# A change to a kernel

A Trainium2 kernel in raw Bass. Each change is traced through the code before it is run; then its result is given, and at the end why.

## The inputs

From the reference program:

~~~python
kernel_name = 'mk_vit_tower_cls_d1_tok_img1024_r4_ad4f4f'
~~~

The reference program's inputs, by name, type and shape:

~~~text
x: float32 [32, 64, 256, 4]
cls_tok: float32 [1, 1, 256]
L0_tok_Wq_w: float32 [64, 64]
L0_tok_Wq_b: float32 [64]
L0_tok_Wk_w: float32 [64, 64]
L0_tok_Wk_b: float32 [64]
L0_tok_Wv_w: float32 [64, 64]
L0_tok_Wv_b: float32 [64]
L0_tok_w_bias: float32 [256, 256]
L0_tok_out_w: float32 [256, 256]
L0_tok_out_b: float32 [256]
L0_tok_ln_g: float32 [256]
L0_tok_ln_b: float32 [256]
L0_tok_local_mask: bool [256, 256]
L0_attn_basis_q: float32 [32, 256]
L0_attn_phase_q: float32 [256, 32]
L0_attn_amp_q: float32 [256, 32]
L0_attn_basis_k: float32 [32, 256]
L0_attn_phase_k: float32 [256, 32]
L0_attn_amp_k: float32 [256, 32]
L0_attn_basis_v: float32 [32, 256]
L0_attn_phase_v: float32 [256, 32]
L0_attn_amp_v: float32 [256, 32]
L0_attn_basis_o: float32 [32, 256]
L0_attn_phase_o: float32 [256, 32]
L0_attn_amp_o: float32 [256, 32]
L0_ffn_w12: float32 [8, 512, 256]
L0_ffn_w3: float32 [8, 256, 256]
L0_ffn_shared_w1: float32 [1024, 256]
L0_ffn_shared_w2: float32 [1024, 256]
L0_ffn_shared_w3: float32 [256, 1024]
L0_ffn_router_w: float32 [8, 256]
L0_ffn_expert_bias: float32 [8]
~~~

## The kernel

This version passes the check below. Parts that the changes do not touch are left out, as marked.

~~~python
from contextlib import ExitStack
import numpy as np
import concourse.bass as bass
from concourse import mybir
F32 = mybir.dt.float32
F32R = mybir.dt.float32r
U8 = mybir.dt.uint8
ALU = mybir.AluOpType
ACT = mybir.ActivationFunctionType
AX_X = mybir.AxisListType.X
B, C, L, H = 32, 64, 256, 4
D = C * H
P = 128
LT = L // P
FT = D // P
NH, HD, HARM = 16, 16, 32
SLOT = 32
G = NH * SLOT // P
HPG = NH // G
HPF = P // HD
SLOT2 = 64
STACKED = 3 * HD
G2 = NH * SLOT2 // P
NP = L + 2
N = L + 1
CLS = L
NE = 8
# ... lines 28 to 32 left out
TWO_PI_2 = float(np.float32(0.0019350051879882812))
TWO_PI_3 = float(2 * np.pi - TWO_PI_1 - TWO_PI_2)
ROUND = 12582912.0
def build(nc, a, out):
    with ExitStack() as whole:
        def sem(name):
            return whole.enter_context(nc.semaphore(name))
# ... lines 40 to 42 left out
        eye = whole.enter_context(nc.sbuf_tensor("eye", [P, P], F32))
        mhalf = whole.enter_context(nc.sbuf_tensor("mhalf", [P, 2], F32))
        ps = whole.enter_context(nc.psum_tensor("ps", [P, 8, 512], F32))
        with ExitStack() as ctx:
            stage_a(nc, ctx, sem, a, hscr, mv3, rs3, eye, mhalf, ps)
        with ExitStack() as ctx:
            stage_b(nc, ctx, sem, a, out, hscr, mv3, rs3, eye, ps)
def stage_a(nc, ctx, sem, a, hscr, mv3, rs3, eye, mhalf, ps):
    def sb(name, shape, dt=F32):
        return ctx.enter_context(nc.sbuf_tensor(name, shape, dt))
    U = 4
    pT = sb("pT", [P, NH, LT, N])
    spare = pT[:].rearrange("p h t l -> p (h t l)")
    at = [0]
    def temp(*shape):
        at[0] += int(np.prod(shape))
        assert at[0] <= NH * LT * N
        names = "abc"[:len(shape)]
        return spare[:, at[0] - int(np.prod(shape)):at[0]].rearrange(
            "p (%s) -> p %s" % (" ".join(names), " ".join(names)), **dict(zip(names, shape)))
# ... lines 63 to 75 left out
    oner = sb("oner", [2 * SLOT, P], F32R)
# ... lines 77 to 84 left out
    W = sb("W", [P, D])
    Wz = sb("Wz", [3 * HARM, 3, D])
    eyer = sb("eyer", [P, P], F32R)
    vbdm = sb("vbdm", [NH, D])
# ... lines 89 to 105 left out
    z = sb("z", [P, LT, D])
    st = sb("st", [P, LT, 6])
    mv = sb("mv", [P, LT, 2])
    rs = sb("rs", [P, LT])
    st2 = sb("st2", [P, LT, 6])
    mv2 = sb("mv2", [P, LT, 2])
    rs2 = sb("rs2", [P, LT])
    mneg = sb("mneg", [P, LT])
    nb = sb("nb", [P, LT])
    nb2 = sb("nb2", [P, LT])
# ... lines 116 to 127 stand in the diff
    negc_ok = sem("negc_ok")
    negc = sb("negc", [NH, 1])
    vbds = sb("vbds", [STACKED, NH, SLOT], F32R)
    vbd = temp(NH, SLOT)[0:NH]
    vbh = temp(NH, SLOT)[0:NH].bitcast(F32R)
    wo3 = temp(D)
    wos = sb("wos", [3 * HARM, D], F32R)
    va = [sb("va%d" % p, [P, LT, NH, SLOT]) for p in range(2)]
    mx = sb("mx", [P, LT, NH])
    pcs = [sb("pcs%d" % p, [STACKED, NP], F32R) for p in range(2)]
    pce = sb("pce", [NH, NP])
    pcl = sb("pcl", [NH, NP], F32R)
    pcr = [sb("pcr%d" % p, [NH, N]) for p in range(2)]
    og = sb("og", [P, G, N])
# ... lines 142 to 146 left out
    (c_load, c_set, d_step, half_ok, mask_ok, wb_ok, ew_ok, arg_ok, cos_ok, w_ok, clsvar_ok, clsrs_ok, clsz_ok, clsT_ps,
     clsT_ok, clsr_ps, clsr_ok, clsqkv_ps, spread_ok) = (
        sem(x) for x in ("c_load", "c_set", "d_step", "half_ok", "mask_ok", "wb_ok", "ew_ok", "arg_ok", "cos_ok", "w_ok",
                         "clsvar_ok", "clsrs_ok", "clsz_ok", "clsT_ps", "clsT_ok", "clsr_ps", "clsr_ok", "clsqkv_ps",
                         "spread_ok"))
    x_in, h2_out, cls_in = sem("x_in"), sem("h2_out"), sem("cls_in")
    xround_ok, xsp_ok, mixw_ok = sem("xround_ok"), sem("xsp_ok"), sem("mixw_ok")
    q_ps, kv_ps, ek_ok, tq_ok, ekv_ok, sum_ps = (sem(x) for x in ("q_ps", "kv_ps", "ek_ok", "tq_ok", "ekv_ok", "sum_ps"))
    y_step, y_ok, h_ps, ln1, hn_ok, h_st, ln2, z_ok, zt_ps, zt_ok = (
        sem(x) for x in ("y_step", "y_ok", "h_ps", "ln1", "hn_ok", "h_st", "ln2", "z_ok", "zt_ps", "zt_ok"))
    p1, p2, hg_ok = sem("p1"), sem("p2"), sem("hg_ok")
    root1, root2 = sem("root1"), sem("root2")
    pce_ok, pch_ok, pcl_ok, pcs_in = sem("pce_ok"), sem("pch_ok"), sem("pcl_ok"), sem("pcs_in")
# ... lines 160 to 167 stand in the diff
    s_ps, s_ok, pv_ps, og_ok, ot_ps, rc_ok, on_ok, onT_ps, onT_ok, ro_ps, ro_ok, o_ps, h2_ok, ln3, clso_ok = (
        sem(x) for x in ("s_ps", "s_ok", "pv_ps", "og_ok", "ot_ps", "rc_ok", "on_ok", "onT_ps", "onT_ok",
                         "ro_ps", "ro_ok", "o_ps", "h2_ok", "ln3", "clso_ok"))
    loads = [(wkv, a["wkv"]), (wq, a["wq"]), (idn, a["idn"]), (brow, a["brow"]), (bq, a["bq"]), (wbT, a["wbT"]), (mskT, a["mskT"]),
             (outw, a["outw"]), (lng, a["lng"]), (lnb, a["lnb"]), (basT, a["basT"]), (basoT, a["basoT"]),
             (phs, a["phs"]), (amp, a["amp"]), (bdm, a["bdm"]),
             (vbdm, a["vbdm"]), (eye, a["eye"]), (clsr, a["clsr"])]
    LOADED = 16 * len(loads)
    def bank(n, w=512):
        return ps[:, n, 0:w]
    def later(i):
        return not isinstance(i, int) or i > 0
    SN = LT * NH
    PAIRS = LT * G2
    MXN = PAIRS + 2
    VALUES_AT = (6, 9, 12)
    MX_AT = [2, 2, 1, 2, 2, 1, 0, 0, 0, 1, 2, 1, 2, 0, 0, 0]
    mx_upto = [sum(MX_AT[:n]) for n in range(NH + 1)]
# ... lines 186 to 191 stand in the diff
        for b in range(-3, 1):
            step(b, b % U)
        with eng.Fori(0, rounds) as i:
            for p in range(1, U + 1):
                step(U * i + p, p % U)
        for b in range(U * rounds + 1, B + 1):
            step(b, b % U)
    block = ctx.enter_context(nc.Block())
    @block.sync
    def _(sp):
        for k in range(2):
            sp.dma_start(xs[k * C:(k + 1) * C, :],
                         a["x"][0:1].rearrange("n c l h -> (n c) (l h)")).then_inc(x_in, 16)
# ... lines 205 to 214 stand in the diff
        sp.wait_ge(vb_ok, 2)
# ... lines 216 to 231 stand in the diff
                    sp.wait_ge(xsp_ok, b + 4)
# ... lines 233 to 248 stand in the diff
                sp.dma_start(pcs[(p + 1) % 2][2 * HD:3 * HD, :].bitcast(F32), pcs[(p + 1) % 2][0:HD, :].bitcast(F32)).then_inc(pcs_in, 16)
                sp.wait_ge(pcl_ok, b + 2)
                sp.dma_start(pcs[(p + 1) % 2][HD:2 * HD, :].bitcast(F32), pcl[:].bitcast(F32)).then_inc(pcs_in, 16)
        steps_of(sp, step, B // U - 2)
        sp.wait_ge(zt_ps, B)
        sp.dma_start(z[:, 0, :], a["cls32"]).then_inc(cls_in, 16)
        sp.wait_ge(h2_ok, B + 1)
        sp.dma_start(hscr[B], h2[:]).then_inc(h2_out, 16)
        sp.wait_ge(h2_out, 16 * (B + 2))
    @block.tensor
    def _(pe):
        def mixer_q(j, p):
            pe.wait_ge(xsp_ok, j + 1)
            if later(j):
                pe.wait_ge(lo_ok, 2 * j)
# ... lines 264 to 269 left out
        def mixer_kv(j, p, t):
            if t == 1:
                pe.wait_ge(tq_ok, j + 1)
            pe.matmul(ps[:, 3 - t, :], oner[:], browr[:, 0:H * 2 * C], start=True, stop=False, skip_group_check=True)
# ... lines 274 to 287 left out
        def mixer_out(j, p, t):
# ... lines 289 to 291 left out
            pe.matmul(o, oner[:], browr[:, H * 2 * C:], start=True, stop=False, skip_group_check=True)
# ... lines 293 to 300 left out
        def turn(j):
            pe.wait_ge(z_ok, j + 1)
            for f in range(FT):
                for t in range(LT):
                    last = pe.transpose(ps[:, 2, f * L + t * P:f * L + (t + 1) * P], z[:, t, f * P:(f + 1) * P], eye[:])
# ... lines 306 to 311 left out
        def heads_qk(j, n):
            if n == 0:
                pe.wait_ge(r_ok, j + 1)
                if later(j):
                    pe.wait_ge(v_ok, j)
            else:
                pe.wait_ge(lo_ok, 2 * j + 1)
            for f in range(FT):
                last = pe.matmul(ps[:, 2 + f, 0:NP], Wz[:, n, f * P:(f + 1) * P], rT[:], start=True, stop=True)
            last.then_inc(qk_ps, 1)
        def heads_v(m):
            for t in range(LT):
                last = pe.matmul(ps[:, 2, t * D:(t + 1) * D], rT[:, t * P:(t + 1) * P], Wz[:, 2, :], start=True, stop=True)
            last.then_inc(v_ps, 1)
        def cls_tiles(m, p, n):
            pe.wait_ge(lo_ok, 2 * m + 2)
            if later(m):
                pe.wait_ge(negm_ok, m)
            hi, lo = ((khi, klo), (qhi, qlo))[n]
            mm = [(x, y, f) for x, y in ((bdh, hi), (bdh, lo), (bdl, hi)) for f in range(FT)]
            for i, (x, y, f) in enumerate(mm):
# ... lines 333 to 366 stand in the diff
                if later(b):
                    pe.wait_ge(h2_ok, b)
                pe.wait_ge(pcs_in, 32 * b + 32)
                pe.wait_ge(v_ok, b + 1)
            else:
                pe.wait_ge(og_ok, b * G + g)
            pe.matmul(ps[:, 7, 0:NP], vbds[:, g * HPG:(g + 1) * HPG, :].rearrange("p h s -> p (h s)"), pcs[p % 2][:],
                      start=True, stop=False, skip_group_check=True)
            for j in range(HPG):
                h = g * HPG + j
                for t in range(LT):
                    last = pe.matmul(ps[SLOT * j:SLOT * (j + 1), 7, 0:N], va[p % 2][:, t, h, :], pT[:, h, t, :],
                                     start=False, stop=(t == LT - 1), skip_group_check=True)
            last.then_inc(pv_ps, 1)
        def turn_values(b, t):
# ... lines 382 to 385 left out
            for g in range(G):
                last = pe.transpose(ps[:, 7, g * P:(g + 1) * P], og[:, g, t * P:(t + 1) * P], eye[:])
            last.then_inc(ot_ps, 1)
        def turn_back(b):
            pe.wait_ge(on_ok, b * LT + LT)
            for f in range(FT):
                for t in range(LT):
                    last = pe.transpose(ps[:, 7, f * L + t * P:f * L + (t + 1) * P], on[:, t, f * P:(f + 1) * P], eye[:])
# ... lines 394 to 411 left out
        for f in range(FT):
            last = pe.matmul(ps[0:3 * HARM, 5, 16:17], basT[:, f, :], zT[:, f, CLS:N], start=(f == 0), stop=(f == FT - 1))
# ... lines 414 to 416 left out
        for n in range(2):
            for f in range(FT):
                pe.matmul(ps[:, 4, n * FT + f:n * FT + f + 1], Wz[:, n, f * P:(f + 1) * P], rT[:, CLS:N], start=True,
                          stop=True)
        pe.matmul(ps[0:NH, 3, 0:D], rbc[:], Wz[:, 2, :], start=True,
                  stop=True).then_inc(clsqkv_ps, 1)
        def step(b, p):
            for n in range(NH):
                todo = list(range(mx_upto[n], mx_upto[n + 1])) if has(b + 1) else []
# ... lines 426 to 432 stand in the diff
                    heads_qk(b + 2, 0)
                if len(todo) > 1:
                    maxima(b + 1, p + 1, todo[1])
                if has(b - 1):
                    if n == 0:
                        values(b - 1, p - 1, G - 1)
                    if n in (1, 2):
                        turn_values(b - 1, n - 1)
                    if n == 3:
# ... lines 442 to 446 left out
                if has(b) and n in VALUES_AT:
                    values(b, p, VALUES_AT.index(n))
                if has(b + 1):
                    if n == 1:
                        if has(b + 2):
# ... lines 452 to 455 left out
                if has(b + 2):
# ... lines 457 to 462 left out
                if has(b + 3):
                    if n == 4:
                        mixer_q(b + 3, p + 3)
                    if n in (5, 6):
                        mixer_kv(b + 3, p + 3, n - 5)
                    if n in (7, 8):
                        mixer_sum(b + 3, n - 7)
                    if n in (10, 11):
                        mixer_out(b + 3, p + 3, n - 10)
# ... lines 472 to 478 stand in the diff
        pe.wait_ge(clso_ok, B + 1)
        for g in range(G):
            last = pe.transpose(ps[0:B, 3, g * P:(g + 1) * P], clso[:, g, :], eye[:])
        last.then_inc(ot_ps, 1)
        pe.wait_ge(on_ok, LT * B + 1)
        for f in range(FT):
            last = pe.transpose(ps[:, 5, f * B:(f + 1) * B], on[0:B, 0, f * P:(f + 1) * P], eye[0:B, 0:B])
        last.then_inc(onT_ps, 1)
        pe.wait_ge(onT_ok, B + 1)
# ... lines 488 to 494 left out
    def _(act):
        def mixer_gate(j):
            act.wait_ge(q_ps, j + 1)
            act.activation(tq[:].rearrange("p f l -> p (f l)"), bank(2), ACT.Tanh, bias=bqh[:], scale=0.5).then_inc(tq_ok, 1)
        def mixer_exp(j, t):
            act.wait_ge(kv_ps, 2 * j + t + 1)
            kv = bank(3 - t).rearrange("p (h w) -> p h w", h=H)
            act.activation(ek[:, t, :].rearrange("p (h w) -> p h w", h=H), kv[:, :, 0:C], ACT.Exp).then_inc(ek_ok, 1)
        def turned(j):
            act.wait_ge(zt_ps, j + 1)
# ... lines 505 to 510 stand in the diff
            act.wait_ge(s_ps, b * SN + n + 1)
            act.activation(pT[:, h, t, :], ps[:, 4 + n % 3, 0:N], ACT.Exp, scale=HD ** -0.5).then_inc(s_ok, 1)
        def take_group(b, g):
            act.wait_ge(pv_ps, b * G + g + 1)
            if g == 0:
                act.wait_ge(clso_ok, b + 1)
            act.activation(og[:, g, :], ps[:, 7, 0:N], ACT.Copy).then_inc(og_ok, 1)
        def mixer_norm(b, p):
            act.wait_ge(p1, b + 1)
            if not isinstance(b, int) or b >= U:
                act.wait_ge(h2_ok, b - U + 1)
            for t in range(LT):
                act.activation(hres[p % U][:, t, :], ps[:, 3, t * D:(t + 1) * D], ACT.Identity, bias=nb[:, t:t + 1],
                               scale=rs[:, t:t + 1]).then_inc(hn_ok, 1)
        def attn_norm(b, p):
            act.wait_ge(p2, b + 1)
            for t in range(LT):
                last = act.activation(z[:, t, :], hres[p % U][:, t, :], ACT.Identity, bias=nb2[:, t:t + 1],
                                      scale=rs2[:, t:t + 1])
            last.then_inc(z_ok, 1)
        def step(b, p):
            for n in range(NH):
                if n == 0 and has(b + 2):
                    attn_norm(b + 2, p + 2)
                if has(b):
                    exps(b, 2 * n)
                    exps(b, 2 * n + 1)
                if n == 1 and has(b + 2):
                    turned(b + 2)
                if n == 2 and has(b + 2):
                    high(b + 2, p + 2, 0)
                if has(b - 1):
# ... lines 543 to 550 left out
                if has(b) and n in VALUES_AT:
                    take_group(b, VALUES_AT.index(n))
                if has(b + 1):
                    if n == 1:
                        act.wait_ge(v_ps, b + 2)
                        act.activation(va[(p + 1) % 2][:, :, :, 0:HD],
# ... lines 557 to 560 left out
                    if n == 15:
                        act.wait_ge(pcr_ok, b + 2)
                        if has(b):
                            act.wait_ge(pcl_ok, b + 1)
                        act.activation(pce[:, 0:N], pcr[(p + 1) % 2][:], ACT.Exp, scale=HD ** -0.5).then_inc(pce_ok, 1)
                        act.wait_ge(pce_ok, b + 2)
                        act.activation(pcs[(p + 1) % 2][0:HD, :], pce[:], ACT.Copy).then_inc(pch_ok, 1)
                if has(b + 2):
# ... lines 569 to 573 left out
                if has(b + 3):
# ... lines 575 to 585 left out
        act.activation(zT[:, :, CLS:N], ps[:, 6, 0:FT].rearrange("p (f o) -> p f o", o=1), ACT.Copy).then_inc(clsT_ok, 1)
        act.wait_ge(clsr_ps, 1)
        act.activation(rT[:, CLS:NP], ps[0:3 * HARM, 5, 16:17].broadcast_to([3 * HARM, 2]), ACT.Copy).then_inc(clsr_ok, 1)
# ... lines 589 to 594 left out
    def _(dve):
# ... lines 596 to 623 left out
        def attn_stats(b, p):
            dve.wait_ge(h_st, b + 1)
            for t in range(LT):
                dve.bn_stats(st2[:, t, :], hres[p % U][:, t, :]).then_inc(ln2, 1)
# ... lines 628 to 636 left out
        def low(j, p, n):
            dve.wait_ge(hi_ok, 2 * j + n + 1)
            hi, lo = ((qhi, qlo), (khi, klo))[n]
            dve.tensor_tensor(lo[p % 2][:], ps[:, 2:4, 0:NP], hi[p % 2][:], ALU.subtract).then_inc(lo_ok, 1)
        def cls_tiles(m, p):
            dve.wait_ge(mx_ps, m * MXN + 1)
            dve.tensor_reduce(negc[:], ps[0:NH, 0, 0:N], AX_X, ALU.max, negate=True).then_inc(negc_ok, 1)
            dve.wait_ge(negc_ok, m + 1)
            dve.tensor_copy(negr[p % 2][0:NH, CLS:N], negc[:]).then_inc(mx_ok, 1)
            dve.wait_ge(mx_ps, m * MXN + 2)
            if later(m - 1):
                dve.wait_ge(pce_ok, m - 1)
# ... lines 649 to 656 stand in the diff
            dve.reciprocal(rc[:, t * NH:(t + 1) * NH], o[:, :, HD]).then_inc(rc_ok, 1)
            dve.wait_ge(rc_ok, b * LT + t + 1)
            dve.tensor_tensor(on[:, t, :].rearrange("p (h d) -> p h d", d=HD), o[:, :, 0:HD],
                              rc[:, t * NH:(t + 1) * NH].rearrange("p (x o) -> p x o", o=1).broadcast_to([P, NH, HD]),
                              ALU.mult).then_inc(on_ok, 1)
            if t == LT - 1:
                dve.tensor_copy(clso[:, :, bass.ds(b, 1)], og[:, :, CLS:N]).then_inc(clso_ok, 1)
        def residual(b, p):
            dve.wait_ge(o_ps, b + 1)
            dve.wait_ge(h2_out, 16 * b + 16)
            flat = lambda t: t[:].rearrange("p t d -> p (t d)")
            dve.tensor_tensor(flat(h2), bank(7), flat(hres[p % U]), ALU.add).then_inc(h2_ok, 1)
# ... lines 669 to 679 left out
        def step(b, p):
            for n in range(NH):
                if has(b + 1):
                    for i in range(mx_upto[n], mx_upto[n + 1]):
                        maxima(b + 1, i)
                if has(b + 2) and n == 4:
                    low(b + 2, p + 2, 1)
                if has(b - 1):
# ... lines 688 to 695 left out
                if has(b + 2) and n == 2:
                    low(b + 2, p + 2, 0)
                if has(b + 2) and n == 15:
                    cls_tiles(b + 2, p + 2)
                if has(b + 3):
# ... lines 701 to 707 left out
                        mixer_stats(b + 3)
                    if n == 14:
                        attn_stats(b + 3, p + 3)
        dve.memset(oner[:].bitcast(F32), 1.0)
        dve.memset(h2[:], 0.0)
        dve.memset(mh65[:], -0.5)
        dve.memset(mhalf[:], -0.5).then_inc(half_ok, 1)
        dve.memset(clso[:], 0.0).then_inc(clso_ok, 1)
        dve.memset(Wz[:], 0.0)
        dve.memset(one1[:], 1.0)
# ... lines 718 to 723 stand in the diff
        dve.memset(va[0][:], 0.0)
        dve.memset(va[1][:], 0.0).then_inc(d_step, 1)
        dve.wait_ge(d_step, 1)
        dve.memset(va[0][:, :, :, HD:HD + 1], 1.0)
        dve.memset(va[1][:, :, :, HD:HD + 1], 1.0).then_inc(c_set, 1)
        dve.wait_ge(c_load, LOADED)
        steps = [1]
        def chain(ins):
            steps[0] += 1
            ins.then_inc(d_step, 1)
            dve.wait_ge(d_step, steps[0])
        dve.tensor_copy(mskf[:], mskT[:]).then_inc(mask_ok, 1)
        chain(dve.tensor_scalar(tn[:], phs[:], 1.0 / (2 * np.pi), ROUND, ALU.mult, ALU.add))
        chain(dve.tensor_scalar(tr[:], tn[:], ROUND, None, ALU.subtract))
        chain(dve.scalar_tensor_tensor(out=tn[:], in0=tr[:], scalar=-TWO_PI_1, in1=phs[:], op0=ALU.mult, op1=ALU.add))
        chain(dve.scalar_tensor_tensor(out=W[:], in0=tr[:], scalar=-TWO_PI_2, in1=tn[:], op0=ALU.mult, op1=ALU.add))
        chain(dve.scalar_tensor_tensor(out=tn[:], in0=tr[:], scalar=-TWO_PI_3, in1=W[:], op0=ALU.mult, op1=ALU.add))
        chain(dve.scalar_tensor_tensor(out=W[:], in0=tn[:], scalar=-1.0, in1=tn[:], op0=ALU.mult, op1=ALU.max))
        dve.tensor_scalar(tn[:], W[:], -1.0, float(np.pi / 2), ALU.mult, ALU.add).then_inc(arg_ok, 1)
        chain(dve.bn_stats(clsst[:], clsr[:]))
        chain(dve.bn_aggr(clsmv[:], clsst[:]))
        dve.tensor_scalar(clsrs[:], clsmv[:, 1:2], EPS, None, ALU.add).then_inc(clsvar_ok, 1)
        dve.wait_ge(clsrs_ok, 1)
        dve.tensor_scalar(clsz[:], clsr[:], clsmv[:, 0:1], clsrs[:], ALU.subtract, ALU.mult).then_inc(clsz_ok, 1)
        dve.wait_ge(cos_ok, 1)
        chain(dve.tensor_tensor(W[:], tr[:], amp[:], ALU.mult))
# ... lines 750 to 757 stand in the diff
        dve.tensor_copy(wqr[:], wq[:])
        dve.tensor_copy(idr[:], idn[:])
        dve.tensor_scalar(bqh[:], bq[:], 0.5, None, ALU.mult)
        chain(dve.tensor_copy(browr[:], brow[0:2 * SLOT, :]))
        dve.tensor_tensor(wkvr[:, 1, :], wkv[:, 1, :], wkvr[:, 1, :], ALU.subtract)
        dve.tensor_tensor(wqr[:, 1, :, :], wq[:, 1, :, :], wqr[:, 1, :, :], ALU.subtract)
        dve.tensor_tensor(browr[SLOT:2 * SLOT, :], brow[SLOT:2 * SLOT, :], browr[SLOT:2 * SLOT, :],
                          ALU.subtract).then_inc(mixw_ok, 1)
        dve.wait_ge(clsr_ok, 1)
        dve.tensor_copy(rbc[:], rT[:, CLS:N].broadcast_to([3 * HARM, NH])).then_inc(clsr_ok, 1)
        dve.wait_ge(clsqkv_ps, 1)
        for n in range(2):
            for f in range(FT):
                last = dve.tensor_scalar(bdf[:, n, f, :], bdm[:, f, :], ps[:, 4, n * FT + f:n * FT + f + 1], None, ALU.mult)
        chain(last)
# ... lines 773 to 779 stand in the diff
        dve.wait_ge(vb_ok, 1)
        dve.tensor_tensor(vbd[:].bitcast(F32R), vbd[:], vbh[:], ALU.subtract).then_inc(vb_ok, 1)
        dve.wait_ge(wo_in, 16 * 3)
        chain(dve.tensor_copy(wos[:], wo3[0:3 * HARM, :]))
        dve.tensor_tensor(wos[2 * HARM:3 * HARM, :], wo3[2 * HARM:3 * HARM, :], wos[2 * HARM:3 * HARM, :],
                          ALU.subtract).then_inc(wos_ok, 1)
        dve.wait_ge(vb_in, 16 * 3)
        dve.memset(tick[:], 0.0).then_inc(spread_ok, 1)
        steps_of(dve, step)
        dve.wait_ge(ot_ps, LT * B + 1)
        o = ps[0:B, 3, :].rearrange("p (h s) -> p h s", s=SLOT)
        dve.reciprocal(rc[0:B, 0:NH], o[:, :, HD]).then_inc(rc_ok, 1)
        dve.wait_ge(rc_ok, LT * B + 1)
        dve.tensor_tensor(on[0:B, 0, :].rearrange("p (h d) -> p h d", d=HD), o[:, :, 0:HD],
                          rc[0:B, 0:NH].rearrange("p (x o) -> p x o", o=1).broadcast_to([B, NH, HD]),
# ... lines 795 to 810 left out
    def _(pool):
        flat = lambda t: t[:].rearrange("p t d -> p (t d)")
        def split_x(j, p):
            pool.wait_ge(x_in, 32 * j + 32)
            if later(j - 1):
                pool.wait_ge(h_ps, j - 1)
            pool.tensor_tensor(ptick[:], mhalf[:], mhalf[:], ALU.add)
            rows = xs[:].rearrange("p (l h) -> p h l", h=H)
            pool.tensor_copy(xh[p % 2][:], rows).then_inc(xround_ok, 1)
            pool.wait_ge(xround_ok, j + 1)
            pool.tensor_tensor(xh[p % 2][C:P, :, :], rows[C:P, :, :], xh[p % 2][C:P, :, :],
                               ALU.subtract).then_inc(xsp_ok, 1)
            pool.wait_ge(xsp_ok, j + 1)
        def mixer_affine(b, p):
# ... lines 825 to 830 left out
            pool.tensor_tensor(flat(hres[p % U]), flat(hres[p % U]), lng[:], ALU.mult).then_inc(hg_ok, 1)
            pool.wait_ge(hg_ok, b + 1)
            pool.tensor_tensor(flat(hres[p % U]), flat(hres[p % U]), lnb[:], ALU.add).then_inc(h_st, 1)
            pool.wait_ge(ln2, b * 5 + 5)
            pool.tensor_tensor(nb2[:], mv2[:, :, 0], mneg[:], ALU.mult).then_inc(root2, 1)
            pool.tensor_tensor(rs2[:], rs2[:], mhalf[:], ALU.pow).then_inc(root2, 1)
            pool.wait_ge(root2, 2 * b + 2)
            pool.tensor_tensor(nb2[:], nb2[:], rs2[:], ALU.mult).then_inc(p2, 1)
        def cls_keys(m, p):
            pool.wait_ge(negm_ok, m + 1)
            pool.wait_ge(mx_ok, m * MXN + 2)
            pool.tensor_tensor(pcr[p % 2][:], pcr[p % 2][:], negr[p % 2][0:NH, 0:N], ALU.add).then_inc(pcr_ok, 1)
            pool.wait_ge(pch_ok, m + 1)
# ... lines 844 to 849 stand in the diff
        pool.wait_ge(half_ok, 1)
        pool.wait_ge(clsvar_ok, 1)
        pool.tensor_tensor(clsrs[:], clsrs[:], mhalf[0:1, 0:1], ALU.pow).then_inc(clsrs_ok, 1)
        def batch(j, p):
            if has(j + 1):
                split_x(j + 1, p + 1)
            if has(j):
                mixer_affine(j, p)
            if has(j - 2):
                cls_keys(j - 2, p - 2)
        split_x(0, 0)
        for j in range(2 * U):
            batch(j, j)
        with pool.Fori(0, B // U - 3) as i:
            for p in range(U):
                batch(U * i + 2 * U + p, p)
        for j in range(B - U, B + 2):
# ... lines 867 to 869 left out
def stage_b(nc, ctx, sem, a, out, hscr, mv3, rs3, eye, ps):
    def sb(name, shape, dt=F32):
        return ctx.enter_context(nc.sbuf_tensor(name, shape, dt))
# ... lines 873 to 875 left out
    REG = K * L + P
    NT = (TOP * K * L + NE * (P - 1)) // P + 1
# ... lines 878 to 888 left out
    before = sb("before", [P, ONE, NE])
# ... lines 890 to 932 left out
    rows = sb("rows", [1, NT], I32)
# ... lines 934 to 943 left out
    w_hi, w_lo, b_load, r_hi, r_lo = (sem(x) for x in ("w_hi", "w_lo", "b_load", "r_hi", "r_lo"))
    w_in = [sem("w_in0"), sem("w_in1")]
    hb_in, z3_ok, zt3_ps, zhi_ok, zlo_ok, lg_ps, th_ok, gt_step, gate_ok, pos_ps, rt_step, idx_ok, base_ok, kept = (
        sem(x) for x in ("hb_in", "z3_ok", "zt3_ps", "zhi_ok", "zlo_ok", "lg_ps", "th_ok", "gt_step", "gate_ok",
                         "pos_ps", "rt_step", "idx_ok", "base_ok", "kept"))
    zs_out = [sem("zs_out%d" % p) for p in range(3)]
    seen, tail_ok = sem("seen"), sem("tail_ok")
    tail_out, tab_step, tab_ok = sem("tail_out"), sem("tab_step"), sem("tab_ok")
# ... lines 952 to 954 left out
    def later(k):
        return not isinstance(k, int) or k > 0
# ... lines 957 to 963 left out
    with nc.Block() as block:
# ... lines 965 to 988 left out
        def first(k, m):
            return isinstance(k, int) and k < m
        def last_(k, m):
            return isinstance(k, int) and k >= K - m
        @block.tensor
        def _(pe):
            def turn(k, p):
                pe.wait_ge(z3_ok, k + 1)
                if later(k):
                    pe.wait_ge(zlo_ok, k)
                for f in range(FT):
                    for t in range(LT):
                        last = pe.transpose(ps[:, 0, f * L + t * P:f * L + (t + 1) * P], z3[p][:, t, f * P:(f + 1) * P],
                                            eye[:])
                last.then_inc(zt3_ps, 1)
            def router(k):
                pe.wait_ge(zhi_ok, k + 1)
                pe.wait_ge(zlo_ok, k + 1)
                if later(k):
# ... lines 1008 to 1014 left out
            def counts(k):
                pe.wait_ge(gate_ok, k + 1)
                if later(k):
# ... lines 1018 to 1036 left out
        def _(act):
            def prepare(k):
# ... lines 1039 to 1041 left out
                if later(k):
# ... lines 1043 to 1055 left out
        def _(dve):
            def scores(k):
                dve.wait_ge(th_ok, k + 1)
                dve.tensor_scalar(sc[:], th[:], 0.5, 0.5, ALU.mult, ALU.add).then_inc(gt_step, 1)
                dve.wait_ge(gt_step, k * GS + 1)
                dve.tensor_tensor(key[:], sc[:], ebias[:], ALU.add).then_inc(gt_step, 1)
                dve.wait_ge(gt_step, k * GS + 2)
                for t in range(LT):
                    row = key[:, t * NE:(t + 1) * NE]
                    other = row.rearrange("p (o e) -> p o e", o=1).broadcast_to([P, NE, NE])
                    own = row.rearrange("p (e o) -> p e o", o=1).broadcast_to([P, NE, NE])
                    dve.tensor_tensor(gt[:, t * NE:(t + 1) * NE, :], other, own, ALU.is_gt)
                    last = dve.tensor_tensor(eq[:, t * NE:(t + 1) * NE, :], other, own, ALU.is_equal)
                last.then_inc(gt_step, 1)
                dve.wait_ge(gt_step, k * GS + 3)
                f = lambda t: t[:].rearrange("p a b -> p (a b)")
                dve.tensor_tensor(f(eq), f(eq), f(before), ALU.mult).then_inc(gt_step, 1)
                dve.wait_ge(gt_step, k * GS + 4)
                dve.tensor_tensor(f(gt), f(gt), f(eq), ALU.add).then_inc(gt_step, 1)
                dve.wait_ge(gt_step, k * GS + 5)
                dve.tensor_reduce(rank[:], gt[:], AX_X, ALU.add).then_inc(gt_step, 1)
                dve.wait_ge(gt_step, k * GS + 6)
                dve.scalar_tensor_tensor(out=gate[:], in0=rank[:], scalar=1.5, in1=sc[:], op0=ALU.is_lt, op1=ALU.mult)
                dve.tensor_scalar(mask[:], rank[:], 1.5, None, ALU.is_lt).then_inc(gate_ok, 1)
            RS = 7
            def places(k, p, n):
# ... lines 1082 to 1090 left out
                dve.tensor_reduce(smax[:], by_t(slot[:]), AX_X, ALU.max)
                dve.tensor_reduce(ssum[:], by_t(slot[:]), AX_X, ALU.add).then_inc(rt_step, 1)
# ... lines 1093 to 1100 left out
                if later(k):
# ... lines 1102 to 1113 left out
                for c in range(TOP):
                    last = dve.tensor_reduce(gnow[:, c * LT:(c + 1) * LT], by_t(hit[:, c, :]), AX_X, ALU.add)
# ... lines 1116 to 1122 left out
            def step(k, p, n):
                scores(k)
                if not last_(k, 1):
                    low(k + 1)
                places(k, p, n)
# ... lines 1128 to 1174 left out
            chain(dve.tensor_copy(rows[:], tp[:]))
# ... lines 1176 to 1216 left out
    z_in, y_out = [sem("z_in0"), sem("z_in1")], [sem("y_out0"), sem("y_out1")]
    xt_ps, xhi_ok, xlo_ok, x12_ps, xs_ok, xu_ok, xh_ps, xhh_ok, xhl_ok, xy_ps, xy_ok = (
        sem(x) for x in ("xt_ps", "xhi_ok", "xlo_ok", "x12_ps", "xs_ok", "xu_ok", "xh_ps", "xhh_ok", "xhl_ok",
                         "xy_ps", "xy_ok"))
    with nc.Block() as block:
        def valid(i):
            return not isinstance(i, int) or 0 <= i < NT
# ... lines 1224 to 1236 left out
        def _(sp):
            def load(i, p):
                row = sp.value_load(rows[0:1, bass.ds(i, 1)], min_val=0, max_val=NE * REG - P)
                sp.dma_start(zin(p), zs[bass.ds(row, P), :]).then_inc(z_in[p % 2], 16)
# ... lines 1241 to 1259 left out
        def _(pe):
            def unit_of(i):
                return pe.value_load(units[0:1, i:i + 1], min_val=NS, max_val=NU - 1) if valid(i) else None
            def step(i, p, unit_in, unit_out):
                if valid(i + 1):
                    q = (p + 1) % 2
                    pe.wait_ge(z_in[q], 8 * (i + 1 - q) + 16)
                    if not isinstance(i, int) or i + 1 >= 2:
                        pe.wait_ge(xlo_ok, i)
                    for f in range(FT):
                        last = pe.transpose(ps[:, q, f * P:(f + 1) * P], zin(q)[:, f * P:(f + 1) * P], eye[:])
                    last.then_inc(xt_ps, 1)
                if valid(i - 2):
                    pe.wait_ge(xhh_ok, i - 1)
                    pe.wait_ge(xhl_ok, i - 1)
                    if not isinstance(i, int) or i - 2 >= 2:
# ... lines 1276 to 1283 left out
                if valid(i - 1):
                    q = (p + 1) % 2
                    pe.wait_ge(xu_ok, i)
                    if not isinstance(i, int) or i - 1 >= 2:
                        pe.wait_ge(xhl_ok, i - 2)
                    for c in range(2):
                        last = pe.transpose(ps[:, 4 + q, c * P:(c + 1) * P], xu(q)[:, c * P:(c + 1) * P], eye[:])
                    last.then_inc(xh_ps, 1)
                if valid(i):
                    pe.wait_ge(xhi_ok, i + 1)
                    pe.wait_ge(xlo_ok, i + 1)
                    if not isinstance(i, int) or i >= 2:
# ... lines 1296 to 1312 left out
        def _(act):
            def step(i, p):
                q = (p + 1) % 2
                if valid(i + 1):
                    act.wait_ge(xt_ps, i + 2)
                    if not isinstance(i, int) or i + 1 >= 2:
                        act.wait_ge(x12_ps, i)
                    act.activation(zhi[q][:, 0, :], ps[:, q, 0:D], ACT.Copy).then_inc(xhi_ok, 1)
                if valid(i - 2):
                    act.wait_ge(xy_ps, i - 1)
                    if not isinstance(i, int) or i - 2 >= 2:
# ... lines 1324 to 1326 left out
                if valid(i - 1):
                    act.wait_ge(xh_ps, i)
                    if not isinstance(i, int) or i - 1 >= 2:
                        act.wait_ge(xy_ps, i - 2)
                    act.activation(hhi[:, q, 0:UH], ps[:, 4 + q, 0:UH], ACT.Copy).then_inc(xhh_ok, 1)
                if valid(i):
                    act.wait_ge(x12_ps, i + 1)
                    if not isinstance(i, int) or i >= 2:
# ... lines 1335 to 1338 left out
        def _(dve):
            def step(i, p):
# ... lines 1341 to 1348 left out
                if valid(i):
                    dve.wait_ge(xs_ok, i + 1)
                    if not isinstance(i, int) or i >= 2:
# ... lines 1352 to 1354 left out
    hb3_in = [sem("hb3_in0"), sem("hb3_in1")]
    z_ok3, t3_ps, hi3_ok, lo3_ok, hid_ps, sil_ok, uu_ok, hhi_ok, hlo_ok, out_ps, acc_ok, out_d = (
        sem(x) for x in ("z_ok3", "t3_ps", "hi3_ok", "lo3_ok", "hid_ps", "sil_ok", "uu_ok", "hhi_ok", "hlo_ok",
                         "out_ps", "acc_ok", "out_d"))
    idx3_ok, y_in, seen3 = sem("idx3_ok"), sem("y_in"), sem("seen3")
    AN = 1 + TOP
    yg = raw2[:, 0:LT * TOP * D].rearrange("p (t c d) -> p t c d", t=LT, c=TOP)
    with nc.Block() as block:
# ... lines 1363 to 1370 left out
        def _(sp):
            def step(k, p):
                if not isinstance(k, int) or k < K - 2:
# ... lines 1374 to 1376 left out
                if not isinstance(k, int) or k < K - 1:
                    sp.dma_start(out[bass.ds(k, 1), 1:N, :].rearrange("n (t p) d -> p (n t) d", p=P),
# ... lines 1379 to 1385 left out
        def _(pe):
            def turn(k):
                pe.wait_ge(z_ok3, k + 1)
                if later(k):
                    pe.wait_ge(lo3_ok, k)
                for f in range(FT):
                    for t in range(LT):
                        last = pe.transpose(ps[:, 6, f * L + t * P:f * L + (t + 1) * P], z3[0][:, t, f * P:(f + 1) * P],
                                            eye[:])
                last.then_inc(t3_ps, 1)
            def hidden(k, p, u):
# ... lines 1397 to 1399 left out
                if u >= 2 or later(k):
# ... lines 1401 to 1409 left out
            def output(k, u):
                pe.wait_ge(hhi_ok, k * NS + u + 1)
                pe.wait_ge(hlo_ok, k * NS + u + 1)
                if u == 0 and later(k):
# ... lines 1414 to 1422 left out
            def blk(k, p):
                nxt = not isinstance(k, int) or k < K - 1
                for u in range(NS):
# ... lines 1426 to 1428 left out
                    elif later(k):
# ... lines 1430 to 1436 left out
        def _(act):
            def silu(k, u):
                act.wait_ge(hid_ps, k * NS + u + 1)
                if u >= 2 or later(k):
# ... lines 1441 to 1443 left out
            def head(k, u):
                act.wait_ge(uu_ok, k * NS + u + 1)
                if u >= 2 or later(k):
# ... lines 1447 to 1451 left out
            def blk(k, p):
                nxt = not isinstance(k, int) or k < K - 1
# ... lines 1454 to 1461 left out
        def _(dve):
# ... lines 1463 to 1474 left out
            def pick(k):
                if later(k):
# ... lines 1477 to 1479 left out
            def gather(k, p):
                dve.wait_ge(out_ps, k * NS + NS)
                fl = lambda t: t[:].rearrange("p t d -> p (t d)")
                if later(k):
# ... lines 1484 to 1494 left out
            def blk(k, p):
                nxt = not isinstance(k, int) or k < K - 1
                for u in range(NS):
                    product(k, u)
                    split(k, u)
                    if u == 0 and later(k):
# ... lines 1501 to 1523 left out
def layout(i):
    f = lambda x: np.ascontiguousarray(x)
    z = lambda *s: np.zeros(s, np.float32)
    t = {k[3:]: np.asarray(v) for k, v in i.items() if k.startswith("L0_")}
# ... lines 1528 to 1530 left out
    both = np.concatenate([t["tok_Wk_w"].T, t["tok_Wv_w"].T], axis=1)
# ... lines 1532 to 1537 left out
    o["idn"] = f(np.tile(np.eye(C, dtype=np.float32), (2, 1)))
    brow = z(P, H * 2 * C + D)
    brow[0:2 * SLOT:SLOT] = np.concatenate([np.tile(np.concatenate([t["tok_Wk_b"], t["tok_Wv_b"]]), H), t["tok_out_b"]])
    o["brow"] = brow
    o["bq"] = f(np.tile(t["tok_Wq_b"], 2)[:, None])
    o["wbT"] = tiles(t["tok_w_bias"].T)
    o["mskT"] = tiles(t["tok_local_mask"].T)
    o["outw"] = tiles(t["tok_out_w"])
    o["lng"] = f(np.tile(t["tok_ln_g"][None], (P, LT)))
    o["lnb"] = f(np.tile(t["tok_ln_b"][None], (P, LT)))
    o["basT"] = tiles(np.concatenate([t["attn_basis_" + n].T for n in "qkv"], axis=1))
    o["basoT"] = tiles(np.tile(t["attn_basis_o"].T, (1, 3)))
    for name, src in (("phs", "phase"), ("amp", "amp")):
        o[name] = f(np.concatenate([t[f"attn_{src}_{n}"].T for n in "qkvo"]))
    heads = np.arange(NH)
# ... lines 1553 to 1559 stand in the diff
    o["cls32"] = f(np.tile(cls, (P, 1)))
    sw = [np.asarray(t["ffn_shared_w%d" % n]) for n in (1, 2, 3)]
    wu = z(NU, P, FT * 2 * UH + 2 * D)
    for u in range(NU):
        if u < NS:
            r = slice(u * UH, (u + 1) * UH)
            w_in, w_out = np.concatenate([sw[0][r], sw[1][r]]), sw[2][:, r]
        else:
            w_in, w_out = t["ffn_w12"][u - NS], t["ffn_w3"][u - NS]
        wu[u, :, :FT * 2 * UH] = tiles(w_in.T).reshape(P, -1)
# ... lines 1570 to 1572 left out
    o["ebias"] = f(np.tile(t["ffn_expert_bias"][None], (P, LT)))
    e = np.arange(NE)
    o["before"] = f(np.tile((e[None] < e[:, None]).astype(np.float32)[None], (P, LT, 1)))
    slots = (B + 1) * L + P
    o["earlier"] = f((np.arange(P)[:, None] < np.arange(P)[None]).astype(np.float32))
    o["region"] = f(np.tile((e * slots + 1).astype(np.float32)[None], (P, LT)))
    o["rowid"] = f(np.arange(P, dtype=np.float32)[:, None])
    o["tileid"] = f(np.arange((2 * (B + 1) * L + NE * (P - 1)) // P + 1, dtype=np.float32)[None])
    return o
def kernel(**inputs):
# ... lines 1583 to 1590 left out
    out = nc.dram_tensor("out", (B, N, D), F32, kind="ExternalOutput").ap()
# ... lines 1592 to 1594 left out
~~~

## The check

Each version is built for the chip and then run in the instruction-level simulator with its race detector on. The run must end, and the outputs must be finite and agree with the reference within bounds. A version can fail by a data race, a semaphore race, a deadlock, NaN or inf, wrong values, a read of memory that it has not written, or a refusal by the build. The simulator fills memory that was never written with NaN and refuses most reads of bytes that still belong to an earlier tile.

## Change 1, to the kernel above

~~~diff
--- before.py
+++ after.py
@@ -116,12 +116,12 @@
     st3 = sb("st3", [P, LT, 6])
     zT = sb("zT", [P, FT, N])
     rT = sb("rT", [3 * HARM, NP])
-    qhi = [sb("qhi%d" % p, [P, FT, NP], F32R) for p in range(2)]
-    qlo = [sb("qlo%d" % p, [P, FT, NP], F32R) for p in range(2)]
+    qhi = [sb("qhi", [P, FT, NP], F32R)] * 2
+    qlo = [sb("qlo", [P, FT, NP], F32R)] * 2
     khi = [sb("khi%d" % p, [P, FT, NP], F32R) for p in range(2)]
     klo = [sb("klo%d" % p, [P, FT, NP], F32R) for p in range(2)]
     q2 = [sb("q2_%d" % p, [P, G2, NP], F32R) for p in range(U)]
-    k2 = [sb("k2_%d" % p, [P, G2, NP], F32R) for p in range(U)]
+    km = [sb("km_%d" % p, [P, 2, G2, NP], F32R) for p in range(2)]
     bdh = sb("bdh", [P, 2, FT, P], F32R)
     bdl = sb("bdl", [P, 2, FT, P], F32R)
     negr = [sb("negr%d" % p, [P, NP], F32R) for p in range(2)]
@@ -160,8 +160,9 @@
     wo_in, wos_ok, vb_ok, vb_in, roh_ok = sem("wo_in"), sem("wos_ok"), sem("vb_ok"), sem("vb_in"), sem("roh_ok")
     r_ps, r_ok, qk_ps, v_ps, v_ok, hi_ok, lo_ok = (
         sem(x) for x in ("r_ps", "r_ok", "qk_ps", "v_ps", "v_ok", "hi_ok", "lo_ok"))
-    ones_in = sem("ones_in")
-    stack_in = [sem("stack_in%d" % n) for n in range(2)]
+    ones_in, km_set = sem("ones_in"), sem("km_set")
+    q_in = sem("q_in")
+    k_in = [sem("k_in%d" % n) for n in range(FT)]
     negm_in = sem("negm_in")
     mx_ps, mx_ok, mt_ps, negm_ok = (sem(x) for x in ("mx_ps", "mx_ok", "mt_ps", "negm_ok"))
     pcr_ok, pc_ok = sem("pcr_ok"), sem("pc_ok")
@@ -186,6 +187,9 @@
     assert mx_upto[NH] == PAIRS
     DMAS = 2 * STACKED // HD
     PLACES = (((0, 1), (2,)), ((0, 2), (1,)))
+    MAXROW = SLOT2 + STACKED
+    HALF = G2 // FT
+    QAT = [FT * (g % HALF) + g // HALF for g in range(G2)]
     def has(i):
         return not isinstance(i, int) or 0 <= i < B
     def steps_of(eng, step, rounds=B // U - 1):
@@ -205,10 +209,11 @@
         for dst, src in loads:
             sp.dma_start(dst[:], src).then_inc(c_load, 16)
         sp.wait_ge(half_ok, 1)
-        for t in k2:
+        sp.wait_ge(km_set, 2)
+        for t in km:
             for k in range(2):
-                row = SLOT2 * k + STACKED
-                sp.dma_start(t[row:row + 1, :, :].bitcast(F32), oner[0:24, 0:G2 * NP // 24].bitcast(F32)).then_inc(ones_in, 16)
+                sp.dma_start(t[MAXROW + k:MAXROW + k + 1, k, :, :].bitcast(F32),
+                             oner[0:24, 0:G2 * NP // 24].bitcast(F32)).then_inc(ones_in, 16)
         sp.wait_ge(w_ok, 1)
         for k in range(3):
             sp.dma_start(wo3[k * HARM:(k + 1) * HARM, :], W[3 * HARM:P, :]).then_inc(wo_in, 16)
@@ -216,16 +221,24 @@
         for place, part in ((0, vbh), (1, vbh), (2, vbd)):
             sp.dma_start(vbds[HD * place:HD * (place + 1), :, :].bitcast(F32), part.bitcast(F32)).then_inc(vb_in, 16)
         sp.dma_start(hscr[B], h2[:]).then_inc(h2_out, 16)
-        def spread(j, p, n):
-            sp.wait_ge(lo_ok, 2 * j + n + 1)
-            to, parts = (q2, k2)[n][p % U], ((qhi, qlo), (khi, klo))[n]
-            for part, places in zip(parts, PLACES[n]):
+        def spread_q(j, p):
+            sp.wait_ge(lo_ok, 2 * j + 2)
+            for part, places in zip((qhi, qlo), PLACES[0]):
                 for place in places:
                     for k in range(2):
                         row = SLOT2 * k + HD * place
-                        sp.dma_start(to[row:row + HD, :, :].rearrange("d (j w) l -> d j (w l)", w=FT).bitcast(F32),
+                        sp.dma_start(q2[p % U][row:row + HD, :, :].rearrange("d (j w) l -> d j (w l)", w=FT).bitcast(F32),
                                      part[p % 2][SLOT2 * k:SLOT2 * (k + 1), :, :].rearrange("p w l -> p (w l)").bitcast(F32)
-                                     ).then_inc(stack_in[n], 16)
+                                     ).then_inc(q_in, 16)
+        def spread_k(j, p, f):
+            if not isinstance(j, int) or j >= 2:
+                sp.wait_ge(s_ps, SN * (j - 2) + SN // FT * (f + 1))
+            for part, places in zip((khi, klo), PLACES[1]):
+                for place in places:
+                    for k in range(2):
+                        row = SLOT2 * k + HD * place
+                        sp.dma_start(km[p % 2][row:row + HD, k, HALF * f:HALF * (f + 1), :].rearrange("d j l -> d (j l)").bitcast(F32),
+                                     part[p % 2][SLOT2 * k:SLOT2 * (k + 1), f, :].bitcast(F32)).then_inc(k_in[f], 16)
         def step(b, p):
             if has(b + 4):
                 if later(b + 4):
@@ -233,16 +246,19 @@
                 for k in range(2):
                     sp.dma_start(xs[k * C:(k + 1) * C, :],
                                  a["x"][bass.ds(b + 4, 1)].rearrange("n c l h -> (n c) (l h)")).then_inc(x_in, 16)
+            if has(b + 1):
+                spread_k(b + 1, p + 1, 1)
             if has(b + 2):
-                spread(b + 2, p + 2, 0)
-                spread(b + 2, p + 2, 1)
+                spread_q(b + 2, p + 2)
             if has(b - 1):
                 sp.wait_ge(h2_ok, b)
                 sp.dma_start(hscr[bass.ds(b - 1, 1)].rearrange("n p t d -> p (n t) d"), h2[:]).then_inc(h2_out, 16)
+            if has(b + 2):
+                spread_k(b + 2, p + 2, 0)
             if has(b + 1):
                 sp.wait_ge(negm_ok, b + 2)
                 for k in range(2):
-                    row = SLOT2 * k + STACKED
+                    row = MAXROW + k
                     sp.dma_start(q2[(p + 1) % U][row:row + 1, :, :].bitcast(F32),
                                  negr[(p + 1) % 2][k:NH:2, :].bitcast(F32)).then_inc(negm_in, 16)
                 sp.wait_ge(pch_ok, b + 2)
@@ -333,34 +349,32 @@
                 last = pe.matmul(ps[:, n, 0:NP], x[:, n, f, :], y[p % 2][:, f, :], start=(i == 0), stop=(i == len(mm) - 1))
             last.then_inc(mx_ps, 1)
         def maxima(m, p, i):
-            t, g = i // G2, i % G2
+            g, t = i // LT, i % LT
             if i == 0:
-                for n in range(2):
-                    pe.wait_ge(stack_in[n], 16 * DMAS * (m + 1))
+                pe.wait_ge(q_in, 16 * DMAS * (m + 1))
+                pe.wait_ge(k_in[0], 16 * DMAS * (m + 1))
+            if i == PAIRS // 2:
+                pe.wait_ge(k_in[1], 16 * DMAS * (m + 1))
             pe.wait_ge(mx_ok, m * MXN + i + 2)
             for k in range(2):
-                rows = slice(SLOT2 * k, SLOT2 * k + STACKED)
-                last = pe.matmul(ps[:, k, 0:NP], q2[p % U][rows, g, t * P:(t + 1) * P], k2[p % U][rows, g, :], start=True,
-                                 stop=True)
+                last = pe.matmul(ps[:, k, 0:NP], q2[p % U][0:MAXROW, QAT[g], t * P:(t + 1) * P], km[p % 2][0:MAXROW, k, g, :],
+                                 start=True, stop=True)
             last.then_inc(mx_ps, 1)
         def turn_maxima(m):
             pe.wait_ge(mx_ok, m * MXN + MXN)
             for t in range(LT):
                 last = pe.transpose(ps[0:NH, 0, t * P:(t + 1) * P], mx[:, t, :], eye[:])
             last.then_inc(mt_ps, 1)
-        def scores(b, p, i):
-            g, t = i // LT, i % LT
-            if i == 0:
+        def scores(b, p, n):
+            g, t, k = n // (2 * LT), n // 2 % LT, n % 2
+            if n == 0:
                 pe.wait_ge(negm_in, 32 * b + 32)
-            if i == 0:
-                if later(b):
-                    pe.wait_ge(s_ok, b * SN)
-            else:
-                pe.wait_ge(s_ok, b * SN + 2 * i - 1)
-            for k in range(2):
-                rows = slice(SLOT2 * k, SLOT2 * k + STACKED + 1)
-                pe.matmul(ps[:, 4 + (2 * i + k) % 3, 0:NP], k2[p % U][rows, g, t * P:(t + 1) * P], q2[p % U][rows, g, :],
-                          start=True, stop=True).then_inc(s_ps, 1)
+            if n >= 3:
+                pe.wait_ge(s_ok, b * SN + n - 2)
+            elif later(b):
+                pe.wait_ge(s_ok, b * SN)
+            pe.matmul(ps[:, 4 + n % 3, 0:NP], km[p % 2][0:MAXROW + 2, k, g, t * P:(t + 1) * P], q2[p % U][0:MAXROW + 2, QAT[g], :],
+                      start=True, stop=True).then_inc(s_ps, 1)
         def values(b, p, g):
             pe.wait_ge(s_ok, b * SN + LT * HPG * (g + 1))
             if g == 0:
@@ -426,7 +440,8 @@
                 if todo:
                     maxima(b + 1, p + 1, todo[0])
                 if has(b):
-                    scores(b, p, n)
+                    scores(b, p, 2 * n)
+                    scores(b, p, 2 * n + 1)
                 if n == 1 and has(b + 2):
                     turn(b + 2)
                 if n == 2 and has(b + 2):
@@ -472,7 +487,7 @@
         pe.wait_ge(ew_ok, 1)
         pe.wait_ge(mixw_ok, 1)
         pe.wait_ge(spread_ok, 1)
-        pe.wait_ge(ones_in, 16 * 2 * U)
+        pe.wait_ge(ones_in, 16 * 2 * 2)
         pe.wait_ge(vb_in, 16 * 3)
         pe.wait_ge(wos_ok, 1)
         steps_of(pe, step)
@@ -505,6 +520,8 @@
             act.activation(zT[:, :, 0:L], bank(2).rearrange("p (f l) -> p f l", f=FT), ACT.Copy).then_inc(zt_ok, 1)
         def high(j, p, n):
             act.wait_ge(qk_ps, 2 * j + n + 1)
+            if n == 0 and later(j):
+                act.wait_ge(q_in, 16 * DMAS * j)
             act.activation((qhi, khi)[n][p % 2][:], ps[:, 2:4, 0:NP], ACT.Copy).then_inc(hi_ok, 1)
         def exps(b, n):
             h, t = 2 * (n // (2 * LT)) + n % 2, n // 2 % LT
@@ -649,8 +666,8 @@
             dve.tensor_copy(pcr[p % 2][:], ps[0:NH, 1, 0:N]).then_inc(mx_ok, 1)
         def maxima(m, i):
             dve.wait_ge(mx_ps, m * MXN + i + 3)
-            t, g = i // G2, i % G2
-            dve.tensor_reduce(mx[:, t, 2 * g:2 * g + 2], ps[:, 0:2, 0:N], AX_X, ALU.max, negate=True).then_inc(mx_ok, 1)
+            g, t = i // LT, i % LT
+            dve.tensor_reduce(mx[:, t, 2 * QAT[g]:2 * QAT[g] + 2], ps[:, 0:2, 0:N], AX_X, ALU.max, negate=True).then_inc(mx_ok, 1)
         def normalise(b, t):
             dve.wait_ge(ot_ps, b * LT + t + 1)
             o = ps[:, 7, :].rearrange("p (h s) -> p h s", s=SLOT)
@@ -718,6 +735,8 @@
         for t in negr:
             dve.memset(t[0:NH, :].bitcast(F32), 0.0)
         dve.memset(mv3[:, B * LT:, :], 0.0)
+        for t in q2:
+            dve.memset(t[32:SLOT2, :, :].bitcast(F32), 0.0)
         dve.memset(vbd[:], 0.0)
         dve.memset(pce[:], 0.0)
         dve.memset(mneg[:], -1.0)
@@ -750,8 +769,8 @@
         for n in range(2):
             rows = slice(n * HARM, (n + 1) * HARM)
             for f in range(FT):
-                dve.tensor_copy(Wz[rows, n, f * P:(f + 1) * P].rearrange("p (k d j) -> p k d j", k=2, j=4),
-                                W[rows, :].rearrange("p (j w k d) -> p w k d j", j=4, w=FT, k=2)[:, f])
+                dve.tensor_copy(Wz[rows, n, f * P:(f + 1) * P].rearrange("p (k d j) -> p k d j", k=2, j=HALF),
+                                W[rows, f * P:(f + 1) * P].rearrange("p (j k d) -> p k d j", j=HALF, k=2))
         dve.tensor_copy(Wz[2 * HARM:3 * HARM, 2, :], W[2 * HARM:3 * HARM, :]).then_inc(w_ok, 1)
         dve.tensor_copy(eyer[:], eye[:])
         dve.tensor_copy(wkvr[:], wkv[:])
@@ -773,7 +792,7 @@
         chain(dve.tensor_copy(bdh[:], bdf[:]))
         dve.tensor_tensor(bdl[:].rearrange("p a f h -> p (a f h)"), bdf[:].rearrange("p a f h -> p (a f h)"),
                           bdh[:].rearrange("p a f h -> p (a f h)"), ALU.subtract)
-        dve.tensor_copy(vbd[:, :, HD], eye[0:NH, 0:NH])
+        dve.tensor_copy(vbd[:, :, HD], vbdm[:].rearrange("p (h d) -> p h d", d=HD)[:, :, 0])
         chain(dve.tensor_tensor(vbd[:, :, 0:HD], ps[0:NH, 3, 0:D].rearrange("p (h d) -> p h d", d=HD),
                                 vbdm[:].rearrange("p (h d) -> p h d", d=HD), ALU.mult))
         dve.tensor_copy(vbh[:], vbd[:]).then_inc(vb_ok, 1)
@@ -844,6 +863,8 @@
             if later(m):
                 pool.wait_ge(pcs_in, 32 * m)
             pool.tensor_tensor(pcl[:], pce[:], pcs[p % 2][0:HD, :], ALU.subtract).then_inc(pcl_ok, 1)
+        for t in km:
+            pool.memset(t[:].bitcast(F32), 0.0).then_inc(km_set, 1)
         pool.wait_ge(mask_ok, 1)
         pool.wait_ge(c_load, LOADED)
         pool.tensor_tensor(wbT[:], wbT[:], mskf[:], ALU.mult).then_inc(wb_ok, 1)
@@ -1553,7 +1574,8 @@
     col = np.arange(P)
     head = 4 * (col % 4)[:, None] + 2 * np.arange(FT)[None] + (col // SLOT2)[:, None]
     o["bdm"] = f((col[None, None] == head[:, :, None]).astype(np.float32))
-    o["vbdm"] = f((np.arange(D)[None] // HD == heads[:, None]).astype(np.float32))
+    row = 4 * (heads // 2 % 4) + 2 * (heads // HPF) + heads % 2
+    o["vbdm"] = f((row[np.arange(D)[None] // HD] == heads[:, None]).astype(np.float32))
     o["eye"] = np.eye(P, dtype=np.float32)
     cls = np.asarray(i["cls_tok"]).reshape(1, D)
     o["clsr"] = f(cls)
~~~

### Trace

1. Hunks in order.
- qhi and qlo become one buffer each (listed twice). k2 (four buffers) becomes km, two of [P, 2, G2, NP].
- stack_in becomes q_in, k_in[0], k_in[1], and km_set is new.
- New constants: MAXROW = 112, HALF = 4, QAT = [0,2,4,6,1,3,5,7].
- sync: ones go to km rows 112+k. spread splits into spread_q and spread_k by f. negm goes to q2 rows 112+k.
- PE: maxima contract rows 0:112 and scores rows 0:114. The scores waits are per n and use banks 4 to 6. The ones_in count is 64.
- ACT: high(j, 0) waits on q_in.
- DVE: mx columns go by QAT. There is a q2 memset, a new Wz column order and a new vbd ones column.
- Pool: km memsets. Host: vbdm is permuted.

2. Space. Two buffers of FT*NP*4 = 2064 bytes are dropped. k2 took 4*8256 = 33024 and km takes 2*16512 = 33024. The net is 4128 bytes fewer. Semaphores rise by two.

3. Does the head layout close? Wz column k*64 + d*4 + j of half f now takes W feature f*128 + j*32 + k*16 + d. That is head 8f+2j+k, so g = 4f+j. spread_k reads partitions 64k + 4d + j of half f, in order (d, j, l), and writes km[.., k, 4f+j, :], which is group g. spread_q keeps slot 2j+w with w = f, and QAT[4f+j] = 2j+f. Example: g = 5 gives f = 1, j = 1 and slot 3, in both. scores takes g = n//4, k = n%2, so head 2g+k, which equals exps' `h, t = 2 * (n // (2 * LT)) + n % 2, ...`. Closed.

4. Do the NH-row quantities follow? bdm is unchanged: row 4j+2f+k = 2*QAT[g]+k. maxima writes `mx[:, t, 2 * QAT[g]:2 * QAT[g] + 2]`, the same row. The transpose gives negr in that order, and `negr[..][k:NH:2, :]` delivers row 2*slot+k to q2 slot `slot`. For head h = 8f+2j+k the host's `row` is 4*j + 2*f + k, which matches. vbd multiplies by vbdm and takes its ones column from vbdm[:, h, 0], so row r pairs with its own head. V itself stays in true head order, like pT. Closed.

5. Are all contracted rows written and finite? q2: rows 0:48 and 64:112 come by DMA. Rows 48:64 come from `dve.memset(t[32:SLOT2...])`, and its rows 32:48 are overwritten later, after lo_ok, which follows on DVE past several d_step waits. Rows 112 and 113 come from negm. km is wholly zeroed on Pool; sync waits `km_set, 2` before any DMA into km, and PE waits for ones_in. For k = 0, rows 64:112 of km are zero and row 113 is zero, so the other head's q and negm contribute 0; the row 112 ones add negm. For k = 1 it mirrors. The operands start at partition 0, with 114 rows and 258 columns, inside 128 and 512. The memset on partitions 32:64 and the Pool memset in SBUF are ordinary. The four ones DMAs sum to 64, equal to the wait. Each moves 24*86 = 2064 elements = 8*258.

6. DMA counts. PLACES gives three places times two k, so 6 = DMAS for q_in and 6 for each k_in[f]. q places are hi, hi, lo; k places are hi, lo, hi. The products are hi·hi, hi·lo and lo·hi, as before.

7. Can a DMA wait be met by the next round's increments? The Trainium skill's DMA page says that waits can pass early if two DMAs in flight share a semaphore.
- q_in and k_in[0]: PE waits for m = b+1 at n = 0 of step b, before heads_qk(b+2, 0) at n = 2. spread_q(b+2) and the following spread_k(b+2, 0) sit behind lo_ok 2(b+2)+2. Ordered.
- k_in[1]: the wait is at i = 8, which MX_AT places at n = 4 of step b. spread_k(b+2, 1) comes in sync's step b+1, after negm_ok b+2 in step b. That needs turn_maxima(b+1), after all maxima. For j = 1, which has no s_ps wait, sync's step -1 waits negm_ok 1, after maxima(0). Ordered.

8. Single qhi/qlo: who still reads round j-1 when ACT writes j? The spread DMAs: `act.wait_ge(q_in, 16 * DMAS * j)` demands all of j-1. DVE low(j-1, 0) precedes that through lo_ok. The cls_tiles(j-1) matmul calls on PE are in left-out lines, but DVE consumes them at n = 15 of step j-3 and waits their mx_ps there. ACT reaches high(j, 0) only after qk_ps from heads_qk(j, 0), at n = 2 of step j-2. turn and heads_qk depend on z_ok and r_ok of the later step, and DVE's maxima of step j-2 follow its cls_tiles. The PSUM page states that MATMULs complete in program order, so PE reads before qk_ps are finished. qlo is rewritten after hi_ok, which inherits the same waits. Closed by q_in and qk_ps.

9. km with two buffers: spread_k(j, f) overwrites groups of j-2. SN = 32. For f = 0 it waits s_ps 32(j-2)+16, after scores n = 0..15, groups 0 to 3. For f = 1 it waits +32, all groups. Middle trip j = 10: waits 272 and 288. maxima(8) ran a step earlier on PE. While scores(b) still reads groups 4:8, the f = 0 DMA writes only 0:4. Disjoint.

10. khi/klo are held longer, since f = 1 is spread a step later. spread_k(b+1, 1) reads khi[(b+1)%2] in step b. ACT rewrites it as high(b+3, 1) in step b+1, after a qk_ps issued behind PE's k_in[1] wait at n = 4 of step b. Closed. q2 has four buffers; its reuse is behind lo_ok two steps after scores(j-4).

11. Deadlock? PE at n = 4 of step b needs spread_k(b+1, 1). Sync reaches it after step b-1's negm_ok b+1, pch_ok b+1, pcl_ok b+1 and the xsp_ok b+4 wait. Their producers are ACT n = 15 of step b-1, Pool batch b+2 (split_x(b+3), affine b+2, cls_keys b) and DVE n = 14 of step b-1; as printed, these need PE up to step b-1. PE already needs negm_in of that sync step at n = 0, and the pcs DMAs at n = 6. Its own wait, s_ps 32(b-1)+32, ends at PE step b-1. spread_q(b+2) then waits for DVE n = 4, whose maxima 7 and 8 need only the k_in[1] already issued. The h2_ok b wait comes next, and residual(b-1) needs the store from sync step b-1. spread_k(b+2, 0) then needs PE n = 7 of step b. ACT's q_in wait at step b needs spread_q(b+1) of sync step b-1. Start: spread_k(0,·) and (1,·) wait on no s_ps; spread_k(2, 0) waits 16 in step 0. End: spread_k(31, 1) comes at b = 30, waiting 29*32+32 = 960, which is met. No cycle appears.

12. scores banks: n uses 4+n%3, last used by n-3, and `s_ok, b * SN + n - 2` covers exactly n-3. For n < 3 and b > 0 the wait is on all of b-1. At b = 0, n = 2 now starts without a wait on bank 6; the setup use there, `ps[:, 6, 0:FT]`, was read by ACT before clsT_ok and the clsr chain, ahead of spread_ok. No printed line uses bank 6 between. Closed as far as printed.

13. Weighing. Every permutation agrees, and each shortened buffer has a matching wait. The riskiest new access is the early overwrite of km half f, closed by `sp.wait_ge(s_ps, SN * (j - 2) + SN // FT * (f + 1))`. Next is the single qhi, closed by ACT's q_in wait. The remaining doubt is the left-out PE lines. The forecast is a pass.

Verdict before the run: it passes the check (chance of passing: 88 in 100).

### Result

The version passed the check. It also gave the right result on a Trainium2 chip.

## Why change 1 passed

A near version read memory that it had not written, or went out of bounds:

~~~text
RuntimeError: Attempt to read data for sbuf tensor q2_0 (id: 70) accessed memory that's partially uninitialized
~~~

From that version to this one:

~~~diff
--- before.py
+++ after.py
@@ -188,5 +188,5 @@
     DMAS = 2 * STACKED // HD
     PLACES = (((0, 1), (2,)), ((0, 2), (1,)))
-    MAXROW = SLOT2 + STACKED + 1
+    MAXROW = SLOT2 + STACKED
     HALF = G2 // FT
     QAT = [FT * (g % HALF) + g // HALF for g in range(G2)]
@@ -223,5 +223,5 @@
         sp.dma_start(hscr[B], h2[:]).then_inc(h2_out, 16)
         def spread_q(j, p):
-            sp.wait_ge(lo_ok, 2 * j + 1)
+            sp.wait_ge(lo_ok, 2 * j + 2)
             for part, places in zip((qhi, qlo), PLACES[0]):
                 for place in places:
@@ -232,5 +232,4 @@
                                      ).then_inc(q_in, 16)
         def spread_k(j, p, f):
-            sp.wait_ge(lo_ok, 2 * j + 2)
             if not isinstance(j, int) or j >= 2:
                 sp.wait_ge(s_ps, SN * (j - 2) + SN // FT * (f + 1))
@@ -359,5 +358,5 @@
             pe.wait_ge(mx_ok, m * MXN + i + 2)
             for k in range(2):
-                last = pe.matmul(ps[:, k, 0:NP], q2[p % U][0:MAXROW - 1, QAT[g], t * P:(t + 1) * P], km[p % 2][0:MAXROW - 1, k, g, :],
+                last = pe.matmul(ps[:, k, 0:NP], q2[p % U][0:MAXROW, QAT[g], t * P:(t + 1) * P], km[p % 2][0:MAXROW, k, g, :],
                                  start=True, stop=True)
             last.then_inc(mx_ps, 1)
~~~

The easiest place to break is the contraction height of `scores`. It now reads `q2[p % U][0:MAXROW + 2, QAT[g], :]` in one piece, so every row from 0 to 113 needs a writer.

With `MAXROW = SLOT2 + STACKED`, which is 112, the writers meet without a gap. `spread_q` fills rows 0:48 and 64:112, `dve.memset(t[32:SLOT2, :, :].bitcast(F32), 0.0)` covers 48:64, and `row = MAXROW + k` puts the negm rows at 112 and 113. `km` is zeroed whole, and its ones rows use the same `MAXROW + k`, so each head adds only its own negated maximum.

The near version set `MAXROW` to 113. Its negm rows then landed on 113 and 114, and `scores` read rows 0:115. Row 112 of `q2` had no writer: `spread_q` ends at 112 exclusive and the memset at 64. `maxima`, with `MAXROW - 1`, still read 0:112. The message names `q2_0` as partially uninitialized, which is the buffer of the first batch; it names no instruction, so `scores` as the reader is likely, though it is the only printed read of row 112. `km` had no such hole because Pool clears all its rows.

The deciding rule, that unwritten memory may as a rule not be read, comes from the message; the row counts come from the code.

The trace in hindsight. Step 5 decided it: it gave each row of the 114-row contraction a writer, negm on 112 and 113 included, and that is exactly where the near version fails. Step 13 ranked the `km` half overwrite as riskier; its `s_ps` waits, 272 and 288 for j = 10, recount correctly, as do `QAT`, the 64 for `ones_in` and the 960 at the end.

Step 8 rested partly on left-out PE lines for `cls_tiles`, and step 12 on unseen uses of bank 6. The simulator pass reports no race there in the run made, and the chip run gave the right result.

To carry over. When several row slices of a matmul operand are merged into one tall slice starting at row 0, list a writer for every row in the slice, in both operands, including the single row between the last data block and the appended extra rows.
